# A change to a kernel

A Trainium2 kernel in raw Bass. Each change is traced through the code before it is run; then its result is given, and at the end why.

## The inputs

The reference program's inputs, by name, type and shape:

~~~text
x: float32 [8, 256, 256]
ctx_2048: float32 [8, 77, 512]
mask_BxS2_ik0: int32 [8, 77]
mask_BxS2_if0: int32 [8, 77]
L0_xattn_b: float32 [1]
L0_ffn_gate_w: float32 [256, 8]
L0_ffn_Wg: float32 [8, 256, 704]
L0_ffn_Wu: float32 [8, 256, 704]
L0_ffn_Wd: float32 [8, 704, 256]
L0_ffn_Sg: float32 [256, 352]
L0_ffn_Su: float32 [256, 352]
L0_ffn_Sd: float32 [352, 256]
L1_xattn_W_in: float32 [256, 256]
L1_xattn_b_in: float32 [256]
L1_xattn_g_res: float32 [256]
L1_xattn_g_init: float32 [512]
L1_ffn_gate_w: float32 [32, 256]
L1_ffn_e_bias: float32 [32]
L1_ffn_up_w: float32 [32, 128, 256]
L1_ffn_down_w: float32 [32, 256, 128]
L1_ffn_shared_up_w: float32 [512, 256]
L1_ffn_shared_down_w: float32 [256, 512]
~~~

## The kernel

This version passes the check below. Parts that the changes do not touch are left out, as marked.

~~~python
from contextlib import ExitStack
import numpy as np
import concourse.bass as bass
from concourse import mybir
F32 = mybir.dt.float32
F32R = mybir.dt.float32r
BF16 = mybir.dt.bfloat16
I32 = mybir.dt.int32
U32 = mybir.dt.uint32
ALU = mybir.AluOpType
ACT = mybir.ActivationFunctionType
AX = mybir.AxisListType
P = 128
B, S, D = 8, 256, 256
NT = B * S // P
NG = NT // 4
KV = 77
NH, DH = 8, 32
E0, I0, IS0 = 8, 704, 352
E1 = 32
NBLK = NT * 2 + E0 - 1
WE = 4 * I0 + 6 * D
WSH = 4 * IS0 + 3 * D
C1 = 36
SC = 4
RING = 2 * SC
LAG = 2
EPS = 1e-5
RSQ_MAGIC = 1597463007.0
CI = 0
CL = CI + P
CT = CL + 77
CT2 = CT + 77
CIO = CT2 + 512
CTC = CIO + NBLK
CJ = CTC + 2
CS1 = CJ + 1
CTR = CS1 + 32
CIM = CTR + P
CLO = CIM + 16
NC_ = CLO + 64
# ... lines 42 to 66 left out
class Queue:
    def __init__(self, sem):
        self.sem, self.count, self.items, self.met = sem, 0, [], {}
    def __call__(self, fn, *after, sig=True):
        for w in after:
            if w is None:
                continue
            sem, value = w
            if self.met.get(sem.name, 0) < value:
                self.met[sem.name] = value
                self.items.append((None, sem, value))
        self.items.append((fn, self.sem if sig else None, 1))
        if sig:
            self.count += 1
        return (self.sem, self.count)
    def wait(self, w):
        sem, value = w
        if self.met.get(sem.name, 0) < value:
            self.met[sem.name] = value
            self.items.append((None, sem, value))
    def dma(self, fn, sem, value, *after):
        self(fn, *after, sig=False)
        self.items[-1] = (fn, sem, 16)
        return (sem, value)
    def issue(self, eng):
        for fn, sem, value in self.items:
            if fn is None:
                eng.wait_ge(sem, value)
            else:
                ins = fn(eng)
                if sem is not None:
                    ins.then_inc(sem, value)
def build(nc, x, ctxt, mask, plT, b0, gate0, w0, w0s, winT, b_in, g_res, g_init, gate1, e_bias, w1, consts, out):
    xd = x.rearrange("b (s p) d -> p (b s) d", p=P)
    od = out.rearrange("b (s p) d -> p (b s) d", p=P)
    DX = nc.dram_tensor("sorted_x", (NBLK * P, D), F32).ap()
    DY = nc.dram_tensor("sorted_y", (NBLK * P, D), F32).ap()
    DS = nc.dram_tensor("patches", (2, KV + 1, B * D), F32).ap()
    with ExitStack() as st:
        def alloc(st, name, shape, dt=F32):
            return st.enter_context(nc.sbuf_tensor(name, shape, dt))
        def sb(name, shape, dt=F32):
            return alloc(st, name, shape, dt)
        def sem(name):
            return st.enter_context(nc.semaphore(name))
        pe, act, dve, pool, sp = (Queue(sem("s_" + n)) for n in ("pe", "act", "dve", "pool", "sp"))
        X = sb("X", [P, NT, D])
        CC = sb("CC", [P, NC_])
        IDB = sb("IDB", [P, P], BF16)
        TRB = sb("TRB", [P, P], BF16)
        ONB = sb("ONB", [P, P], BF16)
        EB = sb("EB", [P, 32])
        B0 = sb("B0", [P, 1])
        G0 = sb("G0", [P, 2, 8])
        G1 = sb("G1", [P, 2, 32])
        G1H = sb("G1H", [P, 2, 32], F32R)
        G1L = sb("G1L", [P, 2, 32], F32R)
        GR = sb("GR", [P, 2])
        BNS = sb("BNS", [P, 6])
        MV = sb("MV", [P, NT, 2])
        VE = sb("VE", [P, NT])
        RS = sb("RS", [P, NT])
        RT = sb("RT", [P, NT])
        RI = sb("RI", [P, NT], I32)
        RI2 = sb("RI2", [P, NT], I32)
        R2 = sb("R2", [P, NT])
        XT = sb("XT", [P, 2, 2, P])
        M8 = sb("M8", [P, 8])
        RD = sb("RD", [P, 8])
        PR = sb("PR", [P, 4, NT])
        SLOT = sb("SLOT", [P, 2, NT], U32)
        TAB = sb("TAB", [1, NBLK], I32)
        PB = st.enter_context(nc.psum_tensor("PB", [P, 8, 512], F32))
        s_x = [sem(f"s_x{i}") for i in range(NG)]
        s_in = {n: sem("s_in_" + n) for n in ("cc", "ctx", "mask", "pl", "sm", "gi", "bin", "win", "ws", "w5", "w7", "dp")}
        s_w = [sem(f"s_w{i}") for i in range(5)]
        s_st = [sem(f"s_st{i}") for i in range(2)]
        s_xs = [sem(f"s_xs{i}") for i in range(3)]
        s_zero, s_sc, s_ys, s_spill, s_out = (sem(n) for n in ("s_zero", "s_sc", "s_ys", "s_spill", "s_out"))
        s_ga = [sem(f"s_ga{i}") for i in range(4)]
        ident = CC[:, CI:CI + P]
        one = ExitStack()
        BIG = alloc(one, "BIG", [P, E0, WE])
        WS = alloc(one, "WS", [P, WSH])
        WK = alloc(one, "WK", [P, 5152])
        ROOM = BIG[:, 5:8, :].rearrange("p e c -> p (e c)")
        CX = ROOM[0:KV, 0:4096].rearrange("k (b d) -> k b d", b=B)
        A = ROOM[:, 4096:8320]
        DPA = ROOM[0:KV + 1, 8320:10368].rearrange("k (b d) -> k b d", b=B)
        SELA = ROOM[0:KV + 1, 10368:12416]
        MB = ROOM[:, 12416:13032]
        SS = WK[:, 0:2 * NH * KV].rearrange("p (a h k) -> p a h k", a=2, h=NH)
        PT = WK[0:KV, 1232:2256]
        OT = WK[:, 2256:2512].rearrange("p (h d) -> p h d", h=NH)
        KB = WK[:, 2512:3744].rearrange("p (b c h k) -> p b c h k", b=2, c=2, h=4)
        VA = WK[0:KV, 3744:4272].rearrange("k (b h d) -> k b h d", b=2, h=NH)
        XN = WK[:, 4272:4784].rearrange("p (a d) -> p a d", a=2)
        GI = ROOM[0:KV, 13032:13056]
        MI = WK[:, 0:B * KV].bitcast(I32)
        XNA = BIG[:, 7, 0:NT * D].rearrange("p (t d) -> p t d", t=NT)
        PLT = WK[0:KV, 4784:4792]
        PLI = WK[0:KV, 4792:4800].bitcast(I32)
        GI = WK[0:KV, 4800:5056]
        def load(name, k, dst, src, q=sp, *after):
            return q.dma(lambda e: e.dma_start(dst, src), s_in[name], 16 * k, *after)
        t_cc = load("cc", 1, CC[:], consts)
        t_x = [None] * NG
# ... lines 174 to 184 left out
        t_sm = (s_in["sm"], 80)
        t_bin = load("bin", 1, DPA[KV:KV + 1, :, :], b_in.unsqueeze(0).unsqueeze(0).broadcast_to([1, B, D]))
        t_wsh = load("ws", 1, WS[:], w0s)
        t_w = [sp.dma(lambda e, j=j: e.dma_start(BIG[:, j, :], w0[j]), s_w[j], 16) for j in range(5)]
        def rsqrt(v, y, *after):
            n = v.shape[-1]
            ri, ri2, rt = RI[:, 0:n], RI2[:, 0:n], RT[:, 0:n]
            if v.shape[0] != P:
                ri, ri2, rt = RI[0:v.shape[0], 0:n], RI2[0:v.shape[0], 0:n], RT[0:v.shape[0], 0:n]
            t = dve(lambda e: e.tensor_scalar(ri, v.bitcast(I32), 1, None, ALU.logical_shift_right), *after)
            t = dve(lambda e: e.tensor_scalar(ri2, ri, -1.0, RSQ_MAGIC, ALU.mult, ALU.add), t)
            for k in range(3):
                y0 = ri2.bitcast(F32) if k == 0 else y
                t = dve(lambda e, y0=y0: e.scalar_tensor_tensor(rt, y0, -0.5, y0, ALU.mult, ALU.mult), t)
                t = dve(lambda e: e.tensor_tensor(rt, rt, v, ALU.mult), t)
                t = dve(lambda e, y0=y0: e.scalar_tensor_tensor(y, rt, 1.5, y0, ALU.add, ALU.mult), t)
            return t
        t_idb = dve(lambda e: e.tensor_copy(IDB[:], ident), t_cc)
        t_trb = dve(lambda e: e.tensor_copy(TRB[:], CC[:, CTR:CTR + P]), t_cc)
        t_onb = dve(lambda e: e.memset(ONB[:], 1.0))
        t_kb0 = dve(lambda e: e.memset(WK[:, 2512:3744], 0.0))
        t_va0 = dve(lambda e: e.memset(WK[0:KV, 3744:4272], 1.0))
        t_z = pool(lambda e: e.memset(A[:, 0:D], 0.0))
        t_zero = sp.dma(lambda e: e.dma_start(DX.rearrange("(n p) d -> p n d", p=P),
                                              A[:, 0:D].unsqueeze(1).broadcast_to([P, NBLK, D])), s_zero, 16, t_z)
        t = dve(lambda e: e.tensor_scalar(MB, MI, -1.0, 1.0, ALU.mult, ALU.add), t_mask)
        t_mb = dve(lambda e: e.tensor_scalar(MB, MB, -1e30, B0[:, 0:1], ALU.mult, ALU.add), t, t_sm)
        def stats(tile, *after):
            t = dve(lambda e: e.bn_stats(BNS[:], X[:, tile, :]), *after)
            return dve(lambda e: e.bn_aggr(MV[:, tile, :], BNS[:]), t)
        def rstd_of(a, b, *after):
            t = dve(lambda e: e.tensor_scalar(VE[:, a:b], MV[:, a:b, 1], EPS, None, ALU.add), *after)
            return rsqrt(VE[:, a:b], RS[:, a:b], t)
        T_RS = {}
        def first_norm(g):
            t = None
            for i in range(4 * g, 4 * g + 4):
                t = stats(i, t_x[g], t)
            t = rstd_of(4 * g, 4 * g + 4, t)
            T_RS[g] = dve(lambda e: e.tensor_scalar(R2[:, 4 * g:4 * g + 4], RS[:, 4 * g:4 * g + 4],
                                                    float(DH) ** -0.5, None, ALU.mult), t)
        PLB = A[0:KV, 256:256 + B * P].rearrange("k (b p) -> k b p", b=B)
        ROW = A[:, 1280:1280 + B * KV].rearrange("p (u k) -> p u k", u=2)
        HIT = A[:, 1900:1900 + B * KV].rearrange("p (u k) -> p u k", u=2)
        MK = A[:, 2520:2536].rearrange("p (k b) -> p k b", k=2)
        MKB = A[:, 2540:2540 + 16 * KV].rearrange("p (k b j) -> p k b j", k=2, b=B)
        CS = A[0:KV, 3780:3780 + 6 * B].rearrange("k (b s) -> k b s", b=B)
        CM = A[0:KV, 3830:3830 + 2 * B].rearrange("k (b s) -> k b s", b=B)
        CV = A[0:KV, 3850:3858]
        CR = A[0:KV, 3860:3868]
        F = {}
        def job_row(u):
            if u == 0:
                t = dve(lambda e: e.tensor_copy(PLT, PLI), t_pl)
                F["plb"] = dve(lambda e: e.tensor_copy(PLB, PLT.unsqueeze(2).broadcast_to([KV, B, P])), t, t_z)
            for b in range(4):
                t = pe(lambda e, b=b: e.matmul(PB[:, 7, b * KV:(b + 1) * KV], PLB[:, 4 * u + b, :],
                                               CC[0:KV, CT:CT + KV], start=True, stop=True), F["plb"], t_cc,
                       F.get("b7"))
            F["b7"] = dve(lambda e: e.tensor_scalar(ROW[:, u, :], PB[:, 7, 0:4 * KV], -1.0, None, ALU.add), t)
        def job_neg():
            t = dve(lambda e: e.tensor_scalar(HIT, ROW, 0.0, float(S), ALU.is_lt, ALU.mult), F["b7"])
            F["row"] = dve(lambda e: e.tensor_tensor(ROW, ROW, HIT, ALU.add), t)
        def job_mark(k):
            t = dve(lambda e: e.tensor_scalar(HIT, ROW, CC[:, CTC + k:CTC + k + 1], None, ALU.is_equal), F["row"])
            t = dve(lambda e: e.tensor_reduce(MK[:, k, :], HIT.rearrange("p u (b k) -> p (u b) k", k=KV), AX.X,
                                              ALU.max), t)
            F["mk"] = dve(lambda e: e.tensor_copy(MKB[:, k, :, :], MK[:, k, :].unsqueeze(2).broadcast_to([P, B, KV])), t)
            if k == 1:
                F["one"] = dve(lambda e: e.memset(SELA, 1.0))
        def job_cnt(q):
            for b in (2 * q, 2 * q + 1):
                for k in range(2):
                    t = pe(lambda e, b=b, k=k: e.matmul(
                        PB[0:KV, 7, (b % 2) * S:(b % 2 + 1) * S], MKB[:, k, b, :],
                        CC[:, CT2 + k * S:CT2 + (k + 1) * S], start=(k == 0), stop=(k == 1)), F["mk"], F["b7"])
            s = SELA[0:KV, q * 512:(q + 1) * 512]
            F["b7"] = dve(lambda e: e.tensor_scalar(s, PB[0:KV, 7, :], -1.0, 0.0, ALU.add, ALU.max), t, F["one"])
            F["sel"] = dve(lambda e: e.tensor_scalar(s, s, float(KV - 1), CC[0:KV, CJ:CJ + 1],
                                                     ALU.min, ALU.is_equal), F["b7"])
        def job_cstat(q):
            for b in (2 * q, 2 * q + 1):
                t = dve(lambda e, b=b: e.bn_stats(CS[:, b, :], CX[:, b, :]), t_ctx)
                t = dve(lambda e, b=b: e.bn_aggr(CM[:, b, :], CS[:, b, :]), t)
            F["cm"] = t
        def job_crs():
            t = dve(lambda e: e.tensor_tensor(CV, CM[:, :, 0], CM[:, :, 0], ALU.mult), F["cm"])
            t = dve(lambda e: e.tensor_tensor(CV, CV, CM[:, :, 1], ALU.add), t)
            t = dve(lambda e: e.tensor_scalar(CV, CV, EPS, None, ALU.add), t)
            F["cr"] = rsqrt(CV, CR, t)
        HP = A[0:KV, 256:256 + 1024].rearrange("k (q b d) -> k q b d", q=2, b=2)
        def job_hp(q):
            for b in range(2):
                F["hp"] = dve(lambda e, b=b: e.scalar_tensor_tensor(
                    HP[:, q % 2, b, :], CX[:, 2 * q + b, 0:D], CR[:, 2 * q + b:2 * q + b + 1], GI,
                    ALU.mult, ALU.mult), F["cr"], t_gi, F["mk"], F.get(("dp", q - 2)))
        def job_dp(q):
            F[("dp", q)] = pe(lambda e: e.matmul(PB[0:KV, 7, :], CC[0:KV, CL:CL + KV],
                                                 HP[:, q % 2, :, :].rearrange("k b d -> k (b d)"),
                                                 start=True, stop=True), F["hp"], F["b7"])
            F["b7"] = act(lambda e: e.activation(DPA[0:KV, 2 * q:2 * q + 2, :].rearrange("k b d -> k (b d)"),
                                                 PB[0:KV, 7, :], ACT.Copy), F[("dp", q)])
        jobs = [[(job_row, 0)], [(job_row, 1)], [(first_norm, 1), (job_neg,)], [(job_mark, 0)], [(job_mark, 1)],
                [(first_norm, 2)], [(job_cnt, 0), (job_cstat, 0)], [(job_cnt, 1), (job_cstat, 1)],
                [(job_cnt, 2), (job_cstat, 2)], [(first_norm, 3)], [(job_cnt, 3), (job_cstat, 3)], [(job_crs,)],
                [(job_hp, 0)], [(job_dp, 0), (job_hp, 1)], [(job_dp, 1), (job_hp, 2)], [(job_dp, 2), (job_hp, 3)],
                [(job_dp, 3)]]
        TK = [{} for _ in range(NT)]
        def tk(i, what):
            return TK[i].get(what) if 0 <= i < NT else None
        def att_keys(b):
            for c in range(2):
                t = pe(lambda e, c=c: e.transpose(PB[:, 0, c * 80:c * 80 + KV], CX[:, b, c * P:(c + 1) * P],
                                                  CC[0:KV, CI:CI + KV]), t_ctx, t_cc, tk(2 * b - 1, "kb"))
            for j in range(4):
                t2 = act(lambda e, j=j: e.activation(
                    KB[32 * j:32 * j + 32, b % 2, :, j, :],
                    PB[32 * j:32 * j + 32, 0, 0:160].rearrange("p (c k) -> p c k", c=2)[:, :, 0:KV], ACT.Copy),
                    t, t_kb0, tk(2 * b - 3, "L"))
            t3 = pool(lambda e: e.tensor_scalar(
                VA[:, b % 2, :, 0:DH], CX[:, b, D:2 * D].rearrange("k (h d) -> k h d", h=NH), 1.0, 0.0,
                ALU.mult, ALU.add), t_va0, t_ctx, tk(2 * b - 3, "pv"))
            for i in (2 * b, 2 * b + 1):
                TK[i]["kb"], TK[i]["va"] = t2, t3
        def att1(i):
            g = TK[i]
            g["xn"] = dve(lambda e: e.tensor_scalar(XN[:, i % 2, :], X[:, i, :], MV[:, i, 0:1], R2[:, i:i + 1],
                                                    ALU.subtract, ALU.mult), T_RS[i // 4], tk(i - 2, "tq"))
            for c in range(2):
                g["tq"] = pe(lambda e, c=c: e.transpose(PB[:, 1, c * P:(c + 1) * P], XN[:, i % 2, c * P:(c + 1) * P],
                                                        ident), g["xn"], tk(i - 1, "xt"))
            g["xt"] = act(lambda e: e.activation(XT[:, i % 2, :, :].rearrange("p c t -> p (c t)"), PB[:, 1, 0:D],
                                                 ACT.Copy), g["tq"], tk(i - 2, "L"))
            if i % 2 == 0:
                att_keys(i // 2)
        def att2(i):
            g, b = TK[i], i // 2
            for c in range(2):
                g["L"] = pe(lambda e, c=c: e.matmul(PB[:, 2 + c, 0:4 * KV], XT[:, i % 2, c, :],
                                                    KB[:, b % 2, c, :, :].rearrange("p h k -> p (h k)"),
                                                    start=True, stop=True),
                            g["xt"], g["kb"], tk(i - 1, "s1"))
            s = SS[:, i % 2, :, :]
            g["s1"] = dve(lambda e: e.tensor_tensor(
                s.rearrange("p (u h) k -> p u h k", u=2),
                PB[:, 2:4, 0:4 * KV].rearrange("p u (h k) -> p u h k", h=4),
                MB[:, b * KV:(b + 1) * KV].unsqueeze(1).unsqueeze(1).broadcast_to([P, 2, 4, KV]), ALU.add),
                g["L"], t_mb, tk(i - 2, "tp"))
            g["mx"] = dve(lambda e: e.tensor_reduce(M8[:], s, AX.X, ALU.max), g["s1"], tk(i - 1, "s2"))
            g["s2"] = dve(lambda e: e.tensor_tensor(s, s, M8[:].unsqueeze(2).broadcast_to([P, NH, KV]),
                                                    ALU.subtract), g["mx"])
            g["ex"] = act(lambda e: e.activation(s, s, ACT.Exp), g["s2"])
        def att3(i):
            g = TK[i]
            for h in range(NH):
                g["tp"] = pe(lambda e, h=h: e.transpose(PB[0:KV, 4 + h // 4, (h % 4) * P:(h % 4 + 1) * P],
                                                        SS[:, i % 2, h, :], ident), g["ex"], tk(i - 1, "pt"))
            g["pt"] = act(lambda e: e.activation(PT, PB[0:KV, 4:6, :].rearrange("p u c -> p (u c)"), ACT.Copy),
                          g["tp"], tk(i - 1, "pv"))
        def att4(i):
            g, b = TK[i], i // 2
            for h in range(NH):
                g["pv"] = pe(lambda e, h=h: e.matmul(PB[:, 6, h * 33:h * 33 + 33], PT[:, h * P:(h + 1) * P],
                                                     VA[:, b % 2, h, :], start=True, stop=True),
                             g["pt"], g["va"], tk(i - 1, "o1"))
            po = PB[:, 6, 0:NH * 33].rearrange("p (h d) -> p h d", h=NH)
            t = dve(lambda e: e.reciprocal(RD[:], po[:, :, DH]), g["pv"])
            g["o1"] = dve(lambda e: e.tensor_tensor(OT, po[:, :, 0:DH],
                                                    RD[:].unsqueeze(2).broadcast_to([P, NH, DH]), ALU.mult), t)
            g["o2"] = dve(lambda e: e.tensor_tensor(X[:, i, :], X[:, i, :], OT.rearrange("p h d -> p (h d)"),
                                                    ALU.add), g["o1"])
            g["st"] = stats(i, g["o2"])
        first_norm(0)
        for n in range(NT + 3):
            if 0 <= n - 3:
                att4(n - 3)
            if 0 <= n - 2 < NT:
                att3(n - 2)
            if 0 <= n - 1 < NT:
                att2(n - 1)
            if n < NT:
                att1(n)
            if n < len(jobs):
                for f, *a in jobs[n]:
                    f(*a)
        t_att = TK[NT - 1]["st"]
        t_spill = [sp.dma(lambda e: e.dma_start(DS[0], DPA.rearrange("k b d -> k (b d)")), s_spill, 16, F["b7"], t_bin),
                   sp.dma(lambda e: e.dma_start(DS[1], SELA), s_spill, 32, F["sel"])][1]
        t_w.append(load("w5", 1, BIG[:, 5:7, :].rearrange("p e c -> p (e c)"),
                        w0[5:7].rearrange("e p c -> p e c"), sp, t_att, t_spill, TK[NT - 1]["va"], F["mk"]))
        def turned(i, dst, scale, after, hist, back):
            t = dve(lambda e: e.tensor_scalar(dst, X[:, i, :], MV[:, i, 0:1], scale, ALU.subtract, ALU.mult),
                    *after, *(hist.get(i - back, ())[0:1] if back else ()))
            for c in range(2):
                t2 = pe(lambda e, c=c: e.transpose(PB[:, i % 2, c * P:(c + 1) * P], dst[:, c * P:(c + 1) * P],
                                                   ident), t, *hist.get(i - 2, (None, None))[1:])
            return t2
        def bc(ap, n):
            return ap.unsqueeze(len(ap.shape)).broadcast_to([*ap.shape, n])
        def iota(n, m=NT):
            return CC[:, CIO:CIO + n].unsqueeze(1).broadcast_to([P, m, n])
        t_rs2 = rstd_of(0, NT, t_att)
        hist = {}
        LG0 = WK[:, 0:128].rearrange("p (t e) -> p t e", t=NT)
        m8 = WK[:, 128:256].rearrange("p (t e) -> p t e", t=NT)
        i8 = WK[:, 256:384].bitcast(U32).rearrange("p (t e) -> p t e", t=NT)
        if_ = WK[:, 384:512].rearrange("p (t e) -> p t e", t=NT)
        A1 = WK[:, 512:640].rearrange("p (t e) -> p t e", t=NT)
        A2 = WK[:, 640:768].rearrange("p (t e) -> p t e", t=NT)
        MM = WK[:, 768:832].bitcast(BF16).rearrange("p (t e) -> p t e", t=NT)
        TT = WK[:, 832:960].rearrange("p (t e) -> p t e", t=NT)
        NB_ = WK[:, 960:968]
        BS = WK[:, 968:976]
        BB = WK[:, 976:984]
        SF = WK[:, 984:1016].rearrange("p (k t) -> p k t", k=2)
        T1 = WK[:, 1016:1144]
        T2 = WK[0:1, 1144:1144 + NBLK * 8].rearrange("p (i e) -> p i e", e=8)
        TF = WK[0:1, 1456:1456 + NBLK]
        def route_tile(i):
            t2 = turned(i, XNA[:, i, :], RS[:, i:i + 1], [t_rs2, t_spill, t_att], hist, 0)
            t3 = act(lambda e: e.activation(XT[:, i % 2, :, :].rearrange("p c t -> p (c t)"), PB[:, i % 2, 0:D],
                                            ACT.Copy), t2, hist[i - 2][2] if i >= 2 else None)
            for c in range(2):
                t4 = pe(lambda e, c=c: e.matmul(PB[:, 2, i * 8:(i + 1) * 8], XT[:, i % 2, c, :], G0[:, c, :],
                                                start=(c == 0), stop=(c == 1)), t3, t_sm)
            hist[i] = (None, t3, t4)
            return t4
        for i in range(NT):
            t = route_tile(i)
        t_routed = t
        t_lg = dve(lambda e: e.tensor_copy(LG0, PB[:, 2, 0:128].rearrange("p (t e) -> p t e", t=NT)), t)
        for i in range(NT):
            t = dve(lambda e, i=i: e.max(m8[:, i, :], LG0[:, i, :]), t_lg)
        for i in range(NT):
            t = dve(lambda e, i=i: e.max_index(i8[:, i, :], m8[:, i, :], LG0[:, i, :]), t)
        t_m8 = t
        t = dve(lambda e: e.tensor_copy(if_, i8), t)
        t1 = dve(lambda e: e.tensor_tensor(A1, iota(8), bc(if_[:, :, 0], 8), ALU.is_equal), t)
        t2 = dve(lambda e: e.tensor_tensor(A2, iota(8), bc(if_[:, :, 1], 8), ALU.is_equal), t)
        t_mm = dve(lambda e: e.tensor_tensor(MM, A1, A2, ALU.add), t1, t2)
        pe(lambda e: e.matmul(PB[:, 3, 0:128], TRB[:], MM.rearrange("p t e -> p (t e)"), start=True, stop=False,
                              skip_group_check=True), t_mm, t_trb, t_onb)
        for i in range(NT):
            t = pe(lambda e, i=i: e.matmul(PB[:, 3, (i + 1) * 8:136], ONB[:],
                                           MM[:, i, :].unsqueeze(1).broadcast_to([P, NT - i, 8]), start=False,
                                           stop=(i == NT - 1), skip_group_check=True))
        t_cum = t
        PRE = PB[:, 3, 0:128].rearrange("p (t e) -> p t e", t=NT)
        t1v = T1.rearrange("p (e m) -> p e m", e=8)
        t = dve(lambda e: e.tensor_tensor(t1v, bc(PB[:, 3, 128:136], 16),
                                          CC[:, CIM:CIM + 16].unsqueeze(1).broadcast_to([P, 8, 16]), ALU.is_gt), t_cum)
        t = dve(lambda e: e.tensor_reduce(NB_, t1v, AX.X, ALU.add), t)
        t = dve(lambda e: e.tensor_tensor(T1[:, 0:64].rearrange("p (e f) -> p e f", e=8),
                                          NB_.unsqueeze(1).broadcast_to([P, 8, 8]),
                                          CC[:, CLO:CLO + 64].rearrange("p (e f) -> p e f", e=8), ALU.mult), t)
        t_bs = dve(lambda e: e.tensor_reduce(BS, T1[:, 0:64].rearrange("p (e f) -> p e f", e=8), AX.X, ALU.add), t)
        t = dve(lambda e: e.tensor_scalar(BB, BS, float(P), None, ALU.mult), t_bs)
        t = dve(lambda e: e.tensor_tensor(TT, PRE, BB.unsqueeze(1).broadcast_to([P, NT, 8]), ALU.add), t)
        for k, a in enumerate((A1, A2)):
            t = dve(lambda e, a=a: e.tensor_tensor(a, a, TT, ALU.mult), t)
            t = dve(lambda e, a=a, k=k: e.tensor_reduce(SF[:, k, :], a, AX.X, ALU.add), t)
        t_slot = dve(lambda e: e.tensor_copy(SLOT[:], SF), t)
        t = dve(lambda e: e.tensor_tensor(T2, CC[0:1, CIO:CIO + NBLK].unsqueeze(2).broadcast_to([1, NBLK, 8]),
                                          BS[0:1, :].unsqueeze(1).broadcast_to([1, NBLK, 8]), ALU.is_ge), t_bs)
        t = dve(lambda e: e.tensor_reduce(TF, T2[:, :, 1:8], AX.X, ALU.add), t)
        t_tab = dve(lambda e: e.tensor_copy(TAB[:], TF), t)
# ... lines 451 to 453 left out
        t = dve(lambda e: e.reciprocal(PR[:, 0, :], PR[:, 2, :]), t)
        t_pr = dve(lambda e: e.tensor_tensor(PR[:, 1, :], PR[:, 3, :], PR[:, 0, :], ALU.mult), t)
        for i in range(NT):
            for k in range(2):
                pool.dma(lambda e, i=i, k=k: e.indirect_dma_start(
                    out=DX, out_offset=bass.IndirectOffsetOnAxis(ap=SLOT[:, k, i:i + 1], axis=0),
                    in_=XNA[:, i, :], in_offset=None), s_sc, 16, t_slot, t_zero)
        t_sc = (s_sc, 16 * 2 * NT)
        XS = WK[:, 1536:1536 + 768].rearrange("p (a d) -> p a d", a=3)
        SGB = WK[:, 2304:2304 + 704]
        HB = WK[:, 3008:3008 + 1536].rearrange("p (a c) -> p a c", a=2)
        HT = WK[:, 4544:4544 + 608]
        YS = WK[:, 0:512].rearrange("p (a d) -> p a d", a=2)
        HTB = WK[:, 512:512 + 768]
        t_h0 = dve(lambda e: e.memset(WK[:, 3008:3008 + 1536], 0.0), t_att)
        items = [("s", i) for i in range(NT)] + [("b", i) for i in range(NBLK)]
        R = [dict() for _ in items]
        def r(n, what):
            return R[n].get(what) if 0 <= n < len(R) else None
        def fetch(n):
            kind, i = items[n]
            if kind == "b":
                R[n]["x"] = sp.dma(lambda e: e.dma_start(XS[:, i % 3, :], DX[i * P:(i + 1) * P, :]), s_xs[i % 3],
                                   16 * (i // 3 + 1), t_sc, r(n - 3, "tx") if i >= 3 else None, t_routed, t_tab)
        def turn_x(n):
            kind, i = items[n]
            src = XNA[:, i, :] if kind == "s" else XS[:, i % 3, :]
            for c in range(2):
                R[n]["tx"] = pe(lambda e, c=c: e.transpose(PB[:, 6, c * P:(c + 1) * P], src[:, c * P:(c + 1) * P],
                                                           ident), r(n, "x"), r(n - 1, "xt"), t_routed)
            R[n]["xt"] = act(lambda e: e.activation(XT[:, n % 2, :, :].rearrange("p c t -> p (c t)"), PB[:, 6, 0:D],
                                                    ACT.Copy), R[n]["tx"], r(n - 2, "up1"), t_routed)
        def up(n):
            kind, i = items[n]
            if kind == "b":
# ... lines 489 to 493 left out
                def wsl(a, b):
                    return BIG[:, bass.ds(regs[i], 1), a:b].rearrange("p e c -> p (e c)")
                width, halves = I0, 2
            else:
                def wsl(a, b):
                    return WS[:, a:b]
                width, halves = IS0, 1
            for m in range(2):
                for h in range(halves):
                    for k in range(2):
                        a = (2 * m + k) * width + h * 352
                        R[n]["up%d" % m] = pe(lambda e, m=m, h=h, k=k, a=a: e.matmul(
                            PB[:, 2 * m + h, 0:352], XT[:, n % 2, k, :], wsl(a, a + 352),
                            start=(k == 0), stop=(k == 1)),
                            R[n]["xt"], t_wsh, r(n - 1, "sg") if m == 0 else r(n - 1, "h"))
            w = slice(0, halves)
            R[n]["sg"] = act(lambda e: e.activation(SGB[:, 0:352 * halves].rearrange("p (a c) -> p a c", a=halves),
                                                    PB[:, w, 0:352], ACT.Silu), R[n]["up0"], r(n - 1, "h"), t_m8)
            R[n]["h"] = dve(lambda e: e.tensor_tensor(
                HB[:, n % 2, 0:352 * halves].rearrange("p (a c) -> p a c", a=halves),
                SGB[:, 0:352 * halves].rearrange("p (a c) -> p a c", a=halves),
                PB[:, 2:2 + halves, 0:352], ALU.mult), R[n]["sg"], R[n]["up1"], r(n - 2, "th"), t_h0, t_slot, t_tab)
        def turn_h(n):
            kind, i = items[n]
            nch = 6 if kind == "b" else 3
            for j in range(nch):
                R[n]["th"] = pe(lambda e, j=j: e.transpose(PB[:, 4 + j // 4, (j % 4) * P:(j % 4 + 1) * P],
# ... lines 521 to 528 left out
        def down(n):
            kind, i = items[n]
            if kind == "b":
                def wsl(a, b):
                    return BIG[:, bass.ds(regs[i], 1), a:b].rearrange("p e c -> p (e c)")
                base, nch = 4 * I0, 6
            else:
                def wsl(a, b):
                    return WS[:, a:b]
# ... lines 538 to 543 left out
            if kind == "s":
                R[n]["y"] = dve(lambda e: e.tensor_tensor(X[:, i, :], X[:, i, :], PB[:, 7, 0:D], ALU.add), R[n]["dn"])
            else:
                R[n]["y"] = dve(lambda e: e.tensor_copy(YS[:, i % 2, :], PB[:, 7, 0:D]), R[n]["dn"],
                                R[n - 2].get("ys"), t_pr)
# ... lines 549 to 552 left out
        N = len(items)
        turn_x(0)
        for n in range(N + 1):
            if NT - 3 <= n and n + 3 < N:
                fetch(n + 3)
            if n >= 1:
                turn_h(n - 1)
            if n + 1 < N:
                turn_x(n + 1)
                if items[n + 1][0] == "s" and (n + 1) % 4 == 3:
                    q = (n + 1) // 4
                    a, b = q * 1024, (q + 1) * 1024 if q < 3 else WE
                    t = load("w7", q + 1, BIG[:, 7, a:b], w0[7][:, a:b], sp, t_sc, R[n + 1]["tx"])
                    if q == 3:
                        t_w.append(t)
            if n < N:
                up(n)
# ... lines 570 to 574 left out
        XH = sb("XH", [P, 2, NT * P], F32R)
        XL = sb("XL", [P, 2, NT * P], F32R)
        WH = sb("WH", [P, RING, 512], F32R)
        WL = sb("WL", [P, RING, 512], F32R)
        ST = sb("ST", [P, 2, 512])
        FB = sb("FB", [P, 6, 512])
        SG, HQ, HF = FB[:, 0:2, :], FB[:, 2:4, :], FB[:, 4:6, :]
        HH = sb("HH", [P, 3, 512], F32R)
        HL = sb("HL", [P, 3, 512], F32R)
        CT_ = sb("CMBT", [96, NT * P], BF16)
        SEL = sb("SEL", [96, E1 * P], BF16)
        DP = sb("DP", [KV + 1, B, D])
        SELT = sb("SELT", [KV + 1, NT * P])
        WIN = sb("WIN", [P, 2, D])
        XQ = sb("XQ", [P, 2, D])
        GY = sb("GY", [P, 4, 2, D])
        RM = sb("RM", [P, 3072])
        XF = sb("XF", [P, 2, 2, P])
# ... lines 593 to 599 left out
        for k in range(2):
            t_winp = dve(lambda e, k=k: e.tensor_scalar(WIN[:, k, :], WIN[:, k, :], GR[:, k:k + 1], None, ALU.mult),
                         t_win, t_sm)
        class Weights:
            def __init__(self, src, width, n, first_wait, free):
                self.src, self.width, self.n = src, width, n
                self.staged, self.ready = [None] * n, [None] * n
                self.first, self.free = first_wait, free
            def stage(self, c):
                k = stages[0]
                stages[0] += 1
                slot = k % 2
                w = self.width
                self.slot = slot
                self.staged[c] = (sp.dma(lambda e: e.dma_start(ST[:, slot, 0:w], self.src[c]), s_st[slot],
                                         16 * (k // 2 + 1), *split_done.get(k - 2, ())), slot, k)
            def split(self, c, *after):
                t, slot, k = self.staged[c]
                w, r = self.width, c % RING
                th = act(lambda e: e.activation(WH[:, r, 0:w], ST[:, slot, 0:w], ACT.Copy), t, *after)
                tl = pool(lambda e: e.tensor_tensor(WL[:, r, 0:w], ST[:, slot, 0:w], WH[:, r, 0:w].bitcast(F32),
                                                    ALU.subtract), th, *after)
                split_done[k] = (th, tl)
                self.ready[c] = tl
        stages, split_done = [0], {}
        H3 = {}
        def turn3(i, scale, after):
            t = dve(lambda e: e.tensor_scalar(XQ[:, i % 2, :], X[:, i, :], MV[:, i, 0:1], scale, ALU.subtract,
                                              ALU.mult), *after, H3.get("tr%d" % (i % 2)))
            for c in range(2):
                t2 = pe(lambda e, c=c: e.transpose(PB[:, 2 + i % 2, c * P:(c + 1) * P], XQ[:, i % 2, c * P:(c + 1) * P],
                                                   ident), t, *H3.get("rd%d" % (i % 2), ()))
            H3["tr%d" % (i % 2)] = t2
            return t2
        def gather(i):
            for k in range(2):
                t = pool.dma(lambda e, k=k: e.indirect_dma_start(
                    out=GY[:, i % 4, k, :], out_offset=None, in_=DY,
                    in_offset=bass.IndirectOffsetOnAxis(ap=SLOT[:, k, i:i + 1], axis=0)), s_ga[i % 4],
                    16 * (2 * (i // 4) + k + 1), *last0, H3.get(("g", i - 4)))
            H3[("y", i)] = t
        def combine(i):
            t = H3[("y", i)]
            for k in range(2):
                t = dve(lambda e, k=k: e.scalar_tensor_tensor(X[:, i, :], GY[:, i % 4, k, :], PR[:, k, i:i + 1],
                                                              X[:, i, :], ALU.mult, ALU.add), t)
            H3[("g", i)] = t
            return stats(i, t)
        def attend(g):
            a, b = 4 * g, 4 * g + 4
            for i in range(a, b):
                t = combine(i)
                if i + 4 < NT:
                    gather(i + 4)
            t = dve(lambda e: e.tensor_scalar(VE[:, a:b], MV[:, a:b, 1], 1.0 + EPS, EPS * EPS, ALU.mult, ALU.add), t)
            t = rsqrt(VE[:, a:b], RS[:, a:b], t)
            def turn(i):
                t2 = turn3(i, RS[:, i:i + 1], [t])
                H3[("x", i)] = act(lambda e: e.activation(XT[:, i % 2, :, :].rearrange("p c t -> p (c t)"),
                                                          PB[:, 2 + i % 2, 0:D], ACT.Copy), t2, H3.get(("m", i - 2)))
                H3["rd%d" % (i % 2)] = (H3[("x", i)],)
            def mul(i):
                o = PB[:, 4, 0:D]
                for k in range(2):
                    pe(lambda e, k=k: e.matmul(o, XT[:, i % 2, k, :], WIN[:, k, :], start=(k == 0), stop=False),
                       H3[("x", i)], t_winp, H3.get("o"))
                t3 = pe(lambda e: e.matmul(o, SELT[:, i * P:(i + 1) * P], DP[:, i // 2, :], start=False, stop=True),
                        t_dp)
                H3[("m", i)] = t3
                H3["o"] = dve(lambda e: e.tensor_tensor(X[:, i, :], X[:, i, :], o, ALU.add), t3)
                H3["s"] = stats(i, H3["o"])
            for i in range(a, b + 1):
                if i < b:
# ... lines 673 to 675 left out
        def prep(g):
            a, b = 4 * g, 4 * g + 4
            t = rstd_of(a, b, H3["s"])
            def turn(i):
                t2 = turn3(i, RS[:, i:i + 1], [t])
                ps = PB[:, 2 + i % 2, 0:D].rearrange("p (c t) -> p c t", c=2)
                tf = act(lambda e: e.activation(XF[:, i % 2, :, :], ps, ACT.Copy), t2, H3.get(("lo", i - 2)))
                th = act(lambda e: e.activation(XH[:, :, i * P:(i + 1) * P], ps, ACT.Copy), t2)
                H3["rd%d" % (i % 2)] = (tf, th)
                H3[("lo", i)] = pool(lambda e: e.tensor_tensor(XL[:, :, i * P:(i + 1) * P], XF[:, i % 2, :, :],
                                                               XH[:, :, i * P:(i + 1) * P].bitcast(F32),
                                                               ALU.subtract), th)
            def rout(i):
                n = 0
                for c in range(2):
                    for x_, w in ((XH, G1H), (XH, G1L), (XL, G1H)):
                        H3["r"] = pe(lambda e, x_=x_, w=w, c=c, n=n: e.matmul(
                            PB[:, 5, i * 32:(i + 1) * 32], x_[:, c, i * P:(i + 1) * P], w[:, c, :],
                            start=(n == 0), stop=(n == 5)), H3[("lo", i)], t_gates)
                        n += 1
# ... lines 696 to 700 left out
        LG, SCR, SG_ = RM[:, 0:1024], RM[:, 1024:2048], RM[:, 2048:3072]
        def parts(comb, ne, C3, after):
            R = SCR[:, 0:NT * ne].rearrange("p (t e) -> p t e", t=NT)
            t = dve(lambda e: e.tensor_copy(C3[:, :, 0, :], comb), after)
            t = dve(lambda e: e.tensor_tensor(R, comb, C3[:, :, 0, :], ALU.subtract), t)
            t = dve(lambda e: e.tensor_copy(C3[:, :, 1, :], R), t)
            t = dve(lambda e: e.tensor_tensor(R, R, C3[:, :, 1, :], ALU.subtract), t)
            return dve(lambda e: e.tensor_copy(C3[:, :, 2, :], R), t)
        def turn_comb(C3, n, after):
            pb = PB[:, 4:6, :].rearrange("p a c -> p (a c)").bitcast(BF16)
            for i in range(NT):
                t = pe(lambda e, i=i: e.transpose(pb[0:n, i * P:(i + 1) * P], C3[:, i, :, :].rearrange("p a e -> p (a e)"),
                                                  IDB[:]), after)
            return dve(lambda e: e.tensor_copy(CT_[0:n, :], pb[0:n, :]), t)
        def ffn(W, nch, hooks, steps, comb):
            order = []
            for s0 in range(0, nch, SC):
                cs = list(range(s0, min(s0 + SC, nch)))
                for g in range(NG):
                    for c in cs:
                        order.append((s0 // SC, g, c, c == cs[0], c == cs[-1]))
            N = len(order)
            rec = [dict() for _ in order]
# ... lines 724 to 726 left out
            def up(n):
                s0, g, c, first, last = order[n]
                r, b, q = c % RING, n % 2, rec[n]
                o = rec[n - 2] if n >= 2 else {}
                cols = slice(g * 512, g * 512 + 512)
                i = 0
# ... lines 733 to 742 left out
            def mid(n):
                s0, g, c, first, last = order[n]
                b, q = n % 2, rec[n]
                o = rec[n - 2] if n >= 2 else {}
                o3 = rec[n - 3] if n >= 3 else {}
                q["sg"] = act(lambda e: e.activation(SG[:, b, :], PB[:, b, :], ACT.Relu),
                              q["up"], o.get("q"), o.get("h"))
                if c >= SC:
                    q["q"] = dve(lambda e: e.tensor_tensor(HQ[:, b, :], SG[:, b, :], PB[:, 4 + b, :], ALU.mult),
                                 q["sg"], q["bc"])
                    q["h"] = dve(lambda e: e.tensor_tensor(HF[:, b, :], HQ[:, b, :], SG[:, b, :], ALU.mult),
                                 q["q"], o.get("hh"), o.get("hl"))
                else:
                    q["h"] = dve(lambda e: e.tensor_tensor(HF[:, b, :], SG[:, b, :], SG[:, b, :], ALU.mult),
                                 q["sg"], o.get("hh"), o.get("hl"))
            def halve(n):
                b, r3, q = n % 2, n % 3, rec[n]
                o3 = rec[n - 3] if n >= 3 else {}
                q["hh"] = act(lambda e: e.activation(HH[:, r3, :], HF[:, b, :], ACT.Copy), q["h"], o3.get("dn"))
                q["hl"] = pool(lambda e: e.tensor_tensor(HL[:, r3, :], HF[:, b, :], HH[:, r3, :].bitcast(F32),
                                                         ALU.subtract), q["hh"])
            def down(n):
                s0, g, c, first, last = order[n]
                r3, q, r = n % 3, rec[n], c % RING
                wd = slice(256, 512)
                for t4 in range(4):
                    for i, (h, w) in enumerate(((HH, WH), (HH, WL), (HL, WH))):
                        q["dn"] = pe(lambda e, h=h, w=w, i=i, t4=t4: e.matmul(
                            PB[:, 6 + t4 // 2, (t4 % 2) * D:(t4 % 2 + 1) * D],
                            h[:, r3, t4 * P:(t4 + 1) * P], w[:, r, wd],
                            start=(first and i == 0 and t4 % 2 == 0), stop=(last and i == 2),
                            skip_group_check=True), q["hl"], drained[0] if first else None)
                chunk_done[c] = q["dn"]
            def drain(n):
                s0, g, c, first, last = order[n]
                xs = X[:, 4 * g:4 * g + 4, :]
                drained[0] = dve(lambda e: e.tensor_tensor(xs, PB[:, 6:8, :].rearrange("p a (t d) -> p (a t) d", t=2),
                                                           xs, ALU.add), rec[n]["dn"])
                return drained[0]
# ... lines 782 to 838 left out
            def top(src, t):
                for i in range(NT):
                    t = dve(lambda e, i=i: e.max(m8[:, i, :], src[:, i, :]), t)
                    t = dve(lambda e, i=i: e.max_index(i8[:, i, :], m8[:, i, :], src[:, i, :]), t)
                return dve(lambda e: e.tensor_copy(if_, i8), t)
            def chosen(dst, tmp, n, k, t):
                t = dve(lambda e: e.tensor_tensor(dst, iota(n), bc(if_[:, :, 0], n), ALU.is_equal), t)
                for j in range(1, k):
                    t = dve(lambda e, j=j: e.tensor_tensor(tmp, iota(n), bc(if_[:, :, j], n), ALU.is_equal), t)
                    t = dve(lambda e: e.tensor_tensor(dst, dst, tmp, ALU.add), t)
                return t
# ... lines 850 to 868 left out
        def steps(n, comb):
            if n == SC * NG - 4:
                comb.append(route1(None))
                comb.append(t_selx)
        def hook(g):
            def run():
                if g:
                    prep(g)
                if g + 1 < NG:
                    attend(g + 1)
            return run
# ... lines 880 to 885 left out
            def _(e):
                pe.issue(e)
            @block.vector
            def _(e):
                dve.issue(e)
            @block.scalar
            def _(e):
                act.issue(e)
            @block.gpsimd
            def _(e):
                pool.issue(e)
            @block.sync
            def _(e):
                sp.issue(e)
                e.wait_ge(s_out, 16 * NG)
def rows(a):
    return np.moveaxis(a.reshape(*a.shape[:-2], 2, P, a.shape[-1]), -3, -2).reshape(*a.shape[:-2], P, -1)
def weights_l0(i):
    d = np.asarray(i["L0_ffn_Wd"])
    d = np.concatenate([d, np.zeros((E0, 6 * P - I0, D), np.float32)], 1).reshape(E0, 6, P, D)
    w = [rows(np.asarray(i["L0_ffn_Wg"])), rows(np.asarray(i["L0_ffn_Wu"])), d.transpose(0, 2, 1, 3).reshape(E0, P, -1)]
    s = np.asarray(i["L0_ffn_Sd"])
    s = np.concatenate([s, np.zeros((3 * P - IS0, D), np.float32)], 0).reshape(3, P, D).transpose(1, 0, 2)
    ws = [rows(np.asarray(i["L0_ffn_Sg"])), rows(np.asarray(i["L0_ffn_Su"])), s.reshape(P, -1)]
    return np.concatenate(w, 2), np.concatenate(ws, 1)
def chunks_l1(i):
    u = np.concatenate([np.asarray(i["L1_ffn_shared_up_w"]), np.asarray(i["L1_ffn_up_w"]).reshape(E1 * P, D)], 0)
    d = np.concatenate([np.asarray(i["L1_ffn_shared_down_w"]).T,
                        np.asarray(i["L1_ffn_down_w"]).transpose(0, 2, 1).reshape(E1 * P, D)], 0)
    u = u.T.reshape(2, P, C1, P).transpose(2, 1, 0, 3).reshape(C1, P, 2 * P)
    return np.ascontiguousarray(np.concatenate([u, d.reshape(C1, P, D)], 2))
def kernel(**inputs):
# ... lines 918 to 921 left out
    def split_rows(a):
        return np.ascontiguousarray(a.reshape(2, P, -1).transpose(1, 0, 2))
# ... lines 924 to 934 left out
    for name, a in given.items():
        a = np.ascontiguousarray(a)
        arrays[f"in_{name}"] = a
        args.append(nc.dram_tensor(f"in_{name}", a.shape, _mybir.dt.from_np(a.dtype), kind="ExternalInput").ap())
    args.append(nc.dram_tensor("out_x", (B, S, D), _mybir.dt.float32, kind="ExternalOutput").ap())
# ... lines 940 to 943 left out
~~~

## The check

Each version is built for the chip and then run in the instruction-level simulator with its race detector on. The run must end, and the outputs must be finite and agree with the reference within bounds. A version can fail by a data race, a semaphore race, a deadlock, NaN or inf, wrong values, a read of memory that it has not written, or a refusal by the build. The simulator fills memory that was never written with NaN and refuses most reads of bytes that still belong to an earlier tile.

## Change 1, to the kernel above

~~~diff
--- before.py
+++ after.py
@@ -306,10 +306,12 @@
                 ALU.mult, ALU.add), t_va0, t_ctx, tk(2 * b - 3, "pv"))
             for i in (2 * b, 2 * b + 1):
                 TK[i]["kb"], TK[i]["va"] = t2, t3
-        def att1(i):
+        def att0(i):
             g = TK[i]
             g["xn"] = dve(lambda e: e.tensor_scalar(XN[:, i % 2, :], X[:, i, :], MV[:, i, 0:1], R2[:, i:i + 1],
                                                     ALU.subtract, ALU.mult), T_RS[i // 4], tk(i - 2, "tq"))
+        def att1(i):
+            g = TK[i]
             for c in range(2):
                 g["tq"] = pe(lambda e, c=c: e.transpose(PB[:, 1, c * P:(c + 1) * P], XN[:, i % 2, c * P:(c + 1) * P],
                                                         ident), g["xn"], tk(i - 1, "xt"))
@@ -331,7 +333,7 @@
                 MB[:, b * KV:(b + 1) * KV].unsqueeze(1).unsqueeze(1).broadcast_to([P, 2, 4, KV]), ALU.add),
                 g["L"], t_mb, tk(i - 2, "tp"))
             g["mx"] = dve(lambda e: e.tensor_reduce(M8[:], s, AX.X, ALU.max), g["s1"], tk(i - 1, "s2"))
-            g["s2"] = dve(lambda e: e.tensor_tensor(s, s, M8[:].unsqueeze(2).broadcast_to([P, NH, KV]),
+            g["s2"] = pool(lambda e: e.tensor_tensor(s, s, M8[:].unsqueeze(2).broadcast_to([P, NH, KV]),
                                                     ALU.subtract), g["mx"])
             g["ex"] = act(lambda e: e.activation(s, s, ACT.Exp), g["s2"])
         def att3(i):
@@ -350,20 +352,27 @@
             po = PB[:, 6, 0:NH * 33].rearrange("p (h d) -> p h d", h=NH)
             t = dve(lambda e: e.reciprocal(RD[:], po[:, :, DH]), g["pv"])
             g["o1"] = dve(lambda e: e.tensor_tensor(OT, po[:, :, 0:DH],
-                                                    RD[:].unsqueeze(2).broadcast_to([P, NH, DH]), ALU.mult), t)
-            g["o2"] = dve(lambda e: e.tensor_tensor(X[:, i, :], X[:, i, :], OT.rearrange("p h d -> p (h d)"),
+                                                    RD[:].unsqueeze(2).broadcast_to([P, NH, DH]), ALU.mult), t,
+                          tk(i - 1, "o2"))
+            g["o2"] = pool(lambda e: e.tensor_tensor(X[:, i, :], X[:, i, :], OT.rearrange("p h d -> p (h d)"),
                                                     ALU.add), g["o1"])
-            g["st"] = stats(i, g["o2"])
+        def att5(i):
+            TK[i]["st"] = stats(i, TK[i]["o2"])
         first_norm(0)
-        for n in range(NT + 3):
-            if 0 <= n - 3:
-                att4(n - 3)
-            if 0 <= n - 2 < NT:
-                att3(n - 2)
+        att0(0)
+        for n in range(NT + 4):
             if 0 <= n - 1 < NT:
                 att2(n - 1)
             if n < NT:
                 att1(n)
+            if 0 <= n - 3 < NT:
+                att4(n - 3)
+            if 0 <= n - 2 < NT:
+                att3(n - 2)
+            if 0 <= n - 4 < NT:
+                att5(n - 4)
+            if n + 1 < NT:
+                att0(n + 1)
             if n < len(jobs):
                 for f, *a in jobs[n]:
                     f(*a)
@@ -400,8 +409,9 @@
         T1 = WK[:, 1016:1144]
         T2 = WK[0:1, 1144:1144 + NBLK * 8].rearrange("p (i e) -> p i e", e=8)
         TF = WK[0:1, 1456:1456 + NBLK]
-        def route_tile(i):
-            t2 = turned(i, XNA[:, i, :], RS[:, i:i + 1], [t_rs2, t_spill, t_att], hist, 0)
+        def turn_tile(i):
+            return turned(i, XNA[:, i, :], RS[:, i:i + 1], [t_rs2, t_spill, t_att], hist, 0)
+        def route_tile(i, t2):
             t3 = act(lambda e: e.activation(XT[:, i % 2, :, :].rearrange("p c t -> p (c t)"), PB[:, i % 2, 0:D],
                                             ACT.Copy), t2, hist[i - 2][2] if i >= 2 else None)
             for c in range(2):
@@ -409,8 +419,11 @@
                                                 start=(c == 0), stop=(c == 1)), t3, t_sm)
             hist[i] = (None, t3, t4)
             return t4
-        for i in range(NT):
-            t = route_tile(i)
+        t2 = None
+        for i in range(NT + 1):
+            t3, t2 = t2, turn_tile(i) if i < NT else None
+            if i:
+                t = route_tile(i - 1, t3)
         t_routed = t
         t_lg = dve(lambda e: e.tensor_copy(LG0, PB[:, 2, 0:128].rearrange("p (t e) -> p t e", t=NT)), t)
         for i in range(NT):
~~~

### Trace

1. Hunks in order.
 - `att1` is split. `att0(i)` holds the DVE write of `XN[:, i % 2, :]`. `att1(i)` keeps the two PE transposes into bank 1, the ACT copy to `XT`, and `att_keys`.
 - `s2` moves from DVE to Pool, in place on `SS[:, i % 2]`, reading `M8`.
 - `o1` gains a wait on `tk(i - 1, "o2")`, and `o2` moves to Pool (`X`, `OT`). The stats move to `att5`, which touches `BNS` and `MV`.
 - The loop now runs n = 0..19 in the order att2(n-1), att1(n), att4(n-3), att3(n-2), att5(n-4), att0(n+1), jobs.
 - `route_tile` is split, so the turn of tile i is queued before the routing of tile i-1 (banks 0/1, `XT`, bank 2).

2. Do the new Pool operations have legal operands? `s2` reads `SS` and `M8` and writes `SS`; these are views of WK and an SBUF tensor. `o2` reads `X` and `OT`, both SBUF. Neither touches PSUM, which the Trainium skill's PSUM page forbids to GpSimd. Shapes [128, 8, 77] and [128, 256] are unchanged.

3. `XN` under the split: does the normalization precede its transpose, and the reuse follow the old read? `att0(0)` precedes the loop. At n = 0, `att0(1)` writes slot 1. At n = 1, `att1(1)` waits `g["xn"]`, and `att0(2)` waits `tk(0, "tq")`, recorded at n = 0. In the middle, n = 7 queues `att0(8)` with `tk(6, "tq")`. The last is `att0(15)` at n = 14. `T_RS[1]` comes from jobs[2], before `att0(4)` at n = 3. `T_RS[2]` comes from jobs[5] before n = 7, and `T_RS[3]` from jobs[9] before n = 11. No missing key, and slot reuse is held by `tk(i - 2, "tq")`.

4. `M8` and `SS` across DVE, Pool and ACT. `mx(i)` waits `s1(i)` and `tk(i - 1, "s2")`, so it cannot overwrite `M8` while Pool reads it. Pool's `s2` waits `g["mx"]`; ACT's `ex` waits `g["s2"]`, now a Pool value. `s1(i)` waits `tp(i-2)`: att2(3) at n = 4 needs tp(1), queued at n = 3. Each crossing has its token.

5. `OT` and `X`. Pool's `o2(i)` waits `o1(i)`; DVE's `o1(i)` waits `tk(i - 1, "o2")`, present because att4(i-1) ran one trip earlier. `RD` remains on DVE. `xn(i)` reads `X[:, i, :]` before `o1(i)` on the DVE queue and before L(i), which the chain through pv(i) reaches, so Pool's later write of X is ordered. `att5(i)` passes `o2` to `stats`. At n = 19 it handles tile 15, so `t_att` exists.

6. The loop reorder asks a different question: does every `tk` lookup still find a token already recorded? `Queue.__call__` has `if w is None: continue`, so a lookup made too early silently removes a wait.
 - att2(n-1): xt(n-1) and s1(n-2) come from trip n-1, tp(n-3) likewise.
 - att1(n): xt(n-1), and L(n-2) from att2 at trip n-1.
 - att4(n-3): pt(n-3) from trip n-1, o1(n-4).
 - att3(n-2): ex(n-2) from trip n-1; pt(n-3); pv(n-3), because att4(n-3) is earlier in this trip.
 - att_keys(b), inside att1(2b): kb(2b-1), set by att_keys(b-1); L(2b-3), from att2 at trip 2b-2; and `tk(2b - 3, "pv")`, produced by att4(2b-3).
 The last is produced at trip n = 2b, and att4 now follows att1 in that trip. It needs its own trace.

7. Trip n = 4, b = 2. Before the change att4(1) ran first, so `tk(1, "pv")` was set. Now the order is att2(3), att1(4) with att_keys(2), then att4(1). `TK[1].get("pv")` returns None. The Pool instruction writing `VA[:, 0, :, 0:DH]` keeps only `t_va0` and `t_ctx`. The eight matmuls pv(1), queued afterwards on PE, read `VA[:, b % 2, h, :]` with b = 0, hence the same slot 0. They want the values of batch 0, while Pool writes those of batch 2. Trips 6 (pv(3), slot 1) through 14 (pv(11), slot 1) repeat it.

8. Does something else order the Pool write after pv(1)? Pool's earlier work is s2(3), which waits mx(3), after s1(3), which waits L(3). On PE the trip-4 order is L(3), transposes of tile 4, key transposes, then pv(1). So that chain reaches PE only up to L(3), which is before pv(1). o2(0), from trip 3, waits o1(0), which waits pv(0), also short of pv(1). DVE work queued before mx(3), such as xn(4) and job_mark(0), waits on nothing at or after pv(1). Semaphore order gives no path from pv(1) to the write.

9. Is the opposite direction ordered? pv(1) waits `g["pt"]` of tile 1, `g["va"]` recorded for b = 0, and o1(0). pt(1) was queued in trip 3, before the new VA write, and waits tp(1) and pv(0). PE's preceding waits in trip 4 concern xt(3), kb, s1(2), xn(4), xt(3) and kb(3). None carries the Pool value of VA batch 2. The read and write are unordered both ways. In time, s1(3), mx(3) and s2(3) over 616 elements each delay the Pool write, so pv(1) may well read the right data; that is timing, not an order.

10. Can a circular wait come first? Trip queues are PE: L, tq, keys, pv, tp; DVE: s1, mx, reciprocal, o1, stats, xn; Pool: s2, VA, o2; ACT: ex, xt, kb, pt. xn(n+1) is behind o1(n-3), which needs pv(n-3) and o2(n-4). pv(n-3) needs only pt from the prior trip, and tq(n) ahead of it needs xn(n), also prior. No cycle.

11. Routing pipeline: turn(i) looks up hist[i-2], set by route_tile(i-2) in the preceding trip, so its bank i % 2 waits t3(i-2). route_tile(i) waits hist[i-2][2] before overwriting XT. Trip 16 routes tile 15. The final `t` is its matmul. Ordered.

12. Weighing: the certain structural fault is the lost `pv` wait on VA from b = 2 on, present on every schedule as an unordered read and write. Values may stay correct by timing, and no hang or build problem was traced. The forecast is a data race reported on `VA` within WK.

Verdict before the run: it fails with a data race (chance of passing: 4 in 100).

### Result

The version failed with a data race.

~~~text
RaceCondition: Single-core race (core 0)
WRITE(WK) without proper synchronization with prior op READ(WK) which is PE instruction #57, but this WRITE is only synchronized with PE instructions through #52.
Prior Instruction I-128 :  PE Matmult wait:S[s_act]>=17 out=[dt.float32@PB_set+3072:[[4096, 128], [1, 33]]] in=[dt.float32@WK_set+3744:[[5152, 77], [1, 33]], dt.float32@WK_set+1232:[[5152, 77], [1, 128]]] start_tensor_calc=True stop_tensor_calc=True tile_size=(128, 128) tile_position=(0, 0)  update:S[s_pe]++1
Current Instruction I-13029 :  PL TensorScalarPtr out=[dt.float32@WK_set+3744:[[5152, 77], [33, 8], [1, 32]]] in=[dt.float32@BIG_set+23040:[[34816, 77], [1, 256]], 1, 0] op0=AluOpType.mult reverse0=False op1=AluOpType.add reverse1=False apply_transpose=False is_tensor_scalar_addr=False is_scalar_tensor_tensor=False is_tensor_tensor_scan=False negate_second_output=False  update:S[s_pool]++1
~~~

## Trying a fix

Steps 6 to 8 found it. READ(WK) #57 is the first matmul of pv(1) at WK 3744; the Pool TensorScalarPtr is the `VA` write for b = 2, synchronized only through #52, the last L(3). The repair queues that write after `att4`. Separately, `stats` on `BNS` lost its implied order behind DVE's `o2`.

~~~diff
--- before.py
+++ after.py
@@ -210,7 +210,9 @@
         t = dve(lambda e: e.tensor_scalar(MB, MI, -1.0, 1.0, ALU.mult, ALU.add), t_mask)
         t_mb = dve(lambda e: e.tensor_scalar(MB, MB, -1e30, B0[:, 0:1], ALU.mult, ALU.add), t, t_sm)
+        T_BNS = {}
         def stats(tile, *after):
-            t = dve(lambda e: e.bn_stats(BNS[:], X[:, tile, :]), *after)
-            return dve(lambda e: e.bn_aggr(MV[:, tile, :], BNS[:]), t)
+            t = dve(lambda e: e.bn_stats(BNS[:], X[:, tile, :]), *after, T_BNS.get("t"))
+            T_BNS["t"] = dve(lambda e: e.bn_aggr(MV[:, tile, :], BNS[:]), t)
+            return T_BNS["t"]
         def rstd_of(a, b, *after):
             t = dve(lambda e: e.tensor_scalar(VE[:, a:b], MV[:, a:b, 1], EPS, None, ALU.add), *after)
@@ -302,9 +304,12 @@
                     PB[32 * j:32 * j + 32, 0, 0:160].rearrange("p (c k) -> p c k", c=2)[:, :, 0:KV], ACT.Copy),
                     t, t_kb0, tk(2 * b - 3, "L"))
+            for i in (2 * b, 2 * b + 1):
+                TK[i]["kb"] = t2
+        def att_vals(b):
             t3 = pool(lambda e: e.tensor_scalar(
                 VA[:, b % 2, :, 0:DH], CX[:, b, D:2 * D].rearrange("k (h d) -> k h d", h=NH), 1.0, 0.0,
                 ALU.mult, ALU.add), t_va0, t_ctx, tk(2 * b - 3, "pv"))
             for i in (2 * b, 2 * b + 1):
-                TK[i]["kb"], TK[i]["va"] = t2, t3
+                TK[i]["va"] = t3
         def att0(i):
             g = TK[i]
@@ -368,4 +373,6 @@
             if 0 <= n - 3 < NT:
                 att4(n - 3)
+            if n < NT and n % 2 == 0:
+                att_vals(n // 2)
             if 0 <= n - 2 < NT:
                 att3(n - 2)
~~~

At trip 2b, `att_vals(b)` now finds pv(2b-3), so every reused `VA` slot waits for its last reader. Its token exists before `att4(2b)` three trips later. Pool's o2(2b-3) already depends on the same matmuls, so no cycle arises. The `BNS` wait names only earlier DVE work and cannot block. The remaining risk is a hidden race in the other moved operations; their recounted waits look complete, so passing is likely. Chance of passing: 88 in 100.

The patched version passed the check.

The run confirms that the patched version carries no reported race; it was not run on a chip. The patch cures the fault: `att_vals` finds the pv token again, and the reordered loop and the Pool operations stay. It gives up the `VA` write's place ahead of `o2(2b-3)` in Pool's queue. The `BNS` wait does not bear on the reported pair, and no run tested it alone, so its need is not proven.

## Why change 1 failed

A token protects only if its producer is queued before the lookup, for `if w is None: continue` drops a missing one. Before the change `att4` ran first in the trip, and that protected these lines. The rule comes from the code and the message; the Trainium skill adds that engines run independently and synchronize only through semaphores, so a chip could feed batch 2 values to pv(1). Timing may hide that.

The trace in hindsight. Steps 6 to 8 decided it, and step 7's trip and slot numbers recount correctly. Step 10 is false where it says "pv(n-3) needs only pt from the prior trip": the code also waits on `g["va"]` and `tk(i - 1, "o1")`, as step 9 itself lists. Its conclusion survives, since those tokens come from earlier queue entries. The failing result settles that pv(1) and the write of batch 2 are unordered; it does not show that values were wrong. The patched version passed with that order restored. No deciding step rested on left-out lines.

To carry over. When calls in a software-pipelined loop are reordered, check for each token looked up by name that its producer has already been queued at that point, because a lookup that returns None drops the wait silently.
